# A change to a kernel

A Trainium2 kernel in Tile. Each change is traced through the code before it is run; then its result is given, and at the end why.

## The inputs

From the reference program:

~~~python
kernel_name = 'mk_macaron_d1_jaxref_r8_1a96ea'
~~~

The reference program's inputs, by name, type and shape:

~~~text
L0_attn_x: float32 [2, 1024, 128]
L0_attn_W_dkv: float32 [128, 32]
L0_attn_W_uk: float32 [32, 512]
L0_attn_W_uv: float32 [32, 512]
L0_attn_W_dq: float32 [128, 64]
L0_attn_W_uq: float32 [64, 512]
L0_attn_W_qr: float32 [64, 256]
L0_attn_W_kr: float32 [128, 32]
L0_attn_W_out: float32 [512, 128]
L0_attn_idx_wq: float32 [128, 256]
L0_attn_idx_wk: float32 [128, 64]
L0_attn_idx_w: float32 [4]
L0_attn_raw_delta: float32 [16]
L0_ffn_w_qkv: float32 [128, 384]
L0_ffn_w_o: float32 [128, 128]
L0_ffn_g1: float32 [128]
L0_ffn_b1: float32 [128]
L0_ffn_wg: float32 [128, 8]
L0_ffn_w1: float32 [8, 128, 512]
L0_ffn_bb1: float32 [8, 512]
L0_ffn_w2: float32 [8, 512, 128]
L0_ffn_bb2: float32 [8, 128]
L0_ffn_g2: float32 [128]
L0_ffn_b2: float32 [128]
~~~

## The kernel

This version passes the check below. Parts that the changes do not touch are left out, as marked.

~~~python
import math
from contextlib import ExitStack
import numpy as np
import concourse.bass as bass
import concourse.tile as tile
from concourse import mybir
from concourse.bass import ds, ts
from concourse.masks import make_identity
from concourse._compat import with_exitstack
F32 = mybir.dt.float32
BF16 = mybir.dt.bfloat16
I32 = mybir.dt.int32
U32 = mybir.dt.uint32
AF = mybir.ActivationFunctionType
ALU = mybir.AluOpType
AX = mybir.AxisListType
P = 128
B, L, D = 2, 1024, 128
NT = L // P
FH, FD = 16, 8
E, FF = 8, 512
NBLK = 15
NG = 4
H = 8
LW, NR = 64, 32
WIN = 79
SEG = P + WIN
ROW = 64
NEG = -1.0e30
SCALE_F = 1.0 / math.sqrt(FD)
SCALE_A = 96.0 ** -0.5
_C = {}
def _consts():
    cols = []
    def put(name, a):
        a = np.asarray(a, np.float64).reshape(P, -1).astype(np.float32)
        _C[name] = (sum(c.shape[1] for c in cols), a.shape[1])
        cols.append(a)
    p = np.arange(P)
    put("diag", np.where(p[None, :] > p[:, None], NEG, 0.0))
    put("tri", p[:, None] < p[None, :])
    _C["first"] = (0, sum(c.shape[1] for c in cols))
    theta = 1.0 / 10000.0 ** (2.0 * np.arange(16) / 32.0)
# ... lines 44 to 46 left out
    lo = (p % 32 < 16)[:, None]
    put("ra", np.stack([np.where(lo, np.cos(ra), -np.sin(ra)), np.where(lo, np.sin(ra), np.cos(ra))], 2))
    put("rb", np.stack([np.where(lo, -np.sin(ra), -np.cos(ra)), np.where(lo, np.cos(ra), -np.sin(ra))], 2))
    put("rm", (p % 16)[:, None] == np.arange(16)[None, :])
    for nm, pos in (("q", t), ("l", tl)):
        ang = pos[:, :, None] * theta
        put("c" + nm, np.cos(ang))
        put("s" + nm, np.sin(ang))
    a = p // H
    c = np.arange(WIN)
    selm = np.where((p[None, :] // NR) != (a % 4)[:, None], NEG, 0.0)
    locm = np.where((c[None, :] >= a[:, None]) & (c[None, :] <= a[:, None] + 63), 0.0, NEG)
    loc0 = np.where(np.broadcast_to(c[None, :] < LW, (P, WIN)), 0.0, NEG)
    put("mg", np.concatenate([selm, locm, selm, locm], 1))
    put("m0", np.concatenate([selm, loc0, selm, loc0], 1))
    _C["set"] = (0, sum(c.shape[1] for c in cols))
    put("t4", (p[:, None] % 4) == np.arange(4)[None, :])
    put("g4", (p[:, None] // 4) == np.arange(32)[None, :])
    put("io32", np.broadcast_to(np.arange(NR), (P, NR)))
    put("io8", np.broadcast_to(np.arange(8), (P, 8)))
    put("io8k", np.broadcast_to(np.tile(np.arange(8) * 128.0, 8), (P, 64)))
    e = np.arange(8)
    put("tri8", np.broadcast_to((e[None, :] < e[:, None]).reshape(-1), (P, 64)))
    put("blk", np.broadcast_to(np.repeat(np.arange(NBLK), 8), (P, NBLK * 8)))
    s = np.arange(96)
    cand = s[None, :] <= p[:, None] - LW
    fut = s[None, :] > np.maximum(p, 63)[:, None]
    put("k0", cand)
    put("f0", np.where(cand, 0.0, np.where(fut, -3.0e38, -3.3e38)))
    return np.concatenate(cols, 1)
_CST = _consts()
NC, NSET, NFST = _CST.shape[1], _C["set"][1], _C["first"][1]
@with_exitstack
def kernel_body(ctx: ExitStack, tc: tile.TileContext, x, W_dkv, W_uk, W_uv, W_dq, W_uq, W_qr, W_kr,
                        W_out, idx_wq, idx_wk, idx_w, raw_delta, w_qkv, w_o, g1, b1, wg, w1, bb1, w2, bb2,
                        g2, b2, cst, out, dbg=None):
    nc = tc.nc
    V, S, G, T, SP = nc.vector, nc.scalar, nc.gpsimd, nc.tensor, nc.sync
    def bc(ap, shape, *dims):
        for d_ in dims:
            ap = ap.unsqueeze(d_)
        return ap.broadcast_to(shape)
    def after(inst, last):
        tc.add_manual_dep(inst.ins, last.ins.name,
                          mybir.DependencyInfo(mybir.DependencyClass.Sync, mybir.DependencyReason.DATA), reason="group")
    c1 = ctx.enter_context(tc.tile_pool(name="c1", bufs=1))
    pb = ctx.enter_context(tc.tile_pool(name="pb", bufs=2))
    fa = ctx.enter_context(tc.tile_pool(name="fa", bufs=2))
    dr = ctx.enter_context(tc.tile_pool(name="dr", bufs=2, space=bass.MemoryType.DRAM))
    d1 = ctx.enter_context(tc.tile_pool(name="d1", bufs=1, space=bass.MemoryType.DRAM))
    ps = ctx.enter_context(tc.tile_pool(name="ps", bufs=2, space=bass.MemoryType.PSUM))
    BUFS = {"s": 4, "av": 1, "d": 2, "i": 1}
    def bank(tag, dt=F32, n=512):
        return ps.tile([P, n], dt, tag=tag, name="ps_" + tag, bufs=BUFS[tag])
    X = [pb.tile([P, NT, D], F32, tag="X", name=f"X{b}") for b in range(B)]
    def load_x(b, g):
        SP.dma_start(X[b][:, NG * g:NG * g + NG, :], x[b, 512 * g:512 * g + 512].rearrange("(i p) d -> p i d", p=P))
    load_x(0, 0)
    wqkv = fa.tile([P, 2 * D], F32, tag="rr", name="wqkv", bufs=1)
    SP.dma_start(wqkv, w_qkv[:, 0:2 * D])
    wv = c1.tile([P, D], F32, name="wv")
    SP.dma_start(wv, w_qkv[:, 2 * D:3 * D])
    first = fa.tile([P, 512], F32, tag="hT", name="first", bufs=1)
    SP.dma_start(first[:, 0:NFST], cst[:, 0:NFST])
    C = c1.tile([P, NC - NSET], F32, name="C")
    def cc(name):
        o, n = _C[name]
        return C[:, o - NSET:o - NSET + n]
    def rowb(src, n, name):
        t_ = c1.tile([P, n], F32, name=name)
        SP.dma_start(t_, src.partition_broadcast(P))
        return t_
    idf = c1.tile([P, P], F32, name="idf")
    make_identity(nc, idf)
    idb = c1.tile([P, P], BF16, name="idb")
    kst = c1.tile([P, FH // 2, L], BF16, name="kst")
    qz = [[c1.tile([P, 4, 512], BF16, name=f"qz{j}{n}") for n in range(2)] for j in range(2)]
    onesr = fa.tile([2, L], BF16, tag="oT", name="onesr", bufs=1)
    V.memset(onesr, 1.0)
    zt = fa.tile([P, D], F32, tag="xbT", name="zt")
# ... lines 127 to 133 left out
    qD = [d1.tile([2, 50, FH // 2, 512], BF16, name=f"qD{g}") for g in range(2)]
    kD = [d1.tile([2, 48, FH // 2, 512], BF16, name=f"kD{g}") for g in range(2)]
# ... lines 136 to 139 left out
    wqk = c1.tile([P, 2, D], F32, name="wqk")
# ... lines 141 to 143 left out
    diagb = c1.tile([P, P], BF16, name="diagb")
    trib = c1.tile([P, P], BF16, name="trib")
    V.tensor_copy(idb, idf)
    V.tensor_copy(diagb, first[:, 0:P])
    V.tensor_copy(trib, first[:, P:2 * P])
    VP = FH * 9
    Vt = [c1.tile([P, NT * VP + 23], F32, name=f"Vt{b}") for b in range(B)]
    for v_ in Vt:
        G.memset(v_, 1.0)
    load_x(0, 1)
    load_x(1, 0)
    load_x(1, 1)
    wo = c1.tile([P, D], F32, name="wo")
    SP.dma_start(wo, w_o)
    wgs = c1.tile([P, E], F32, name="wgs")
    SP.dma_start(wgs, wg)
    SP.dma_start(C, cst[:, NSET:NC])
    oneb = c1.tile([P, P], BF16, name="oneb")
# ... lines 162 to 167 left out
    xs = [[d1.tile([NBLK * P, D], F32, name=f"xs{b}{g}") for g in range(2)] for b in range(B)]
    ysl = [[d1.tile([NBLK * P, D], F32, name=f"ysl{b}{g}") for g in range(2)] for b in range(B)]
    for b in range(B):
        for g in range(2):
            SP.dma_start(xs[b][g].rearrange("(k p) d -> p k d", p=P), bc(zt, [P, NBLK, D], 1))
    mgb = c1.tile([P, 2 * SEG], BF16, name="mgb")
    m0b = c1.tile([P, 2 * SEG], BF16, name="m0b")
    WA = c1.tile([P, 288], F32, name="WA")
    WB = c1.tile([P, 288], F32, name="WB")
    iwq = c1.tile([P, 256], F32, name="iwq")
    iwk = c1.tile([P, 2, 64], F32, name="iwk")
    Wvo = c1.tile([P, 2, D], F32, name="Wvo")
    esc = d1.tile([E, P, D + 4], F32, name="esc")
    tabs = {}
    RM = c1.tile([64, NR // 2, 2, 16], F32, name="RM")
    for nm, n in (("q", NT), ("l", NT)):
        tabs[nm] = (c1.tile([P, n, 16], F32, name="ct" + nm), c1.tile([P, n, 16], F32, name="st" + nm))
    def setup(su):
        b1t = su.tile([32, P], F32, name="b1t")
        SP.dma_start(b1t, bb1.rearrange("e (c p) -> (e c) p", p=P))
        esb = su.tile([P, E, D + 4], F32, name="esb")
        for e in range(E):
            SP.dma_start(esb[:, e, 0:D], bb2[e].partition_broadcast(P))
        pt = bank("d")
        T.transpose(pt[:, 0:32], b1t, idf[0:32, 0:32])
        V.tensor_copy(esb[:, :, D:D + 4], pt[:, 0:32].rearrange("p (e c) -> p e c", c=4))
        SP.dma_start(esc.rearrange("e p c -> p e c"), esb)
        Cs = su.tile([P, NSET - NFST], F32, name="Cs")
        SP.dma_start(Cs, cst[:, NFST:NSET])
        def cs(name):
            o, n = _C[name]
            return Cs[:, o - NFST:o - NFST + n]
        G.tensor_copy(mgb, cs("mg"))
        G.tensor_copy(m0b, cs("m0"))
# ... lines 202 to 206 left out
        dlt = su.tile([P, 17], F32, name="dlt")
        V.memset(dlt, 0.0)
        SP.dma_start(dlt[:, 0:16], raw_delta.partition_broadcast(P))
        for j in range(4):
            SP.dma_start(dlt[16 * j:16 * j + 16, 16:17], raw_delta.unsqueeze(1))
        dl = su.tile([P, 17], F32, name="dl")
        S.activation(dl, dlt, AF.Exp, scale=-1.0)
        V.tensor_scalar(dl, dl, 1.0, None, ALU.add)
        V.reciprocal(dl, dl)
        cd = su.tile([P, 17], F32, name="cd")
        sd = su.tile([P, 17], F32, name="sd")
        pih = su.tile([P, 1], F32, name="pih")
        V.memset(pih, math.pi)
        S.activation(sd, dl, AF.Sin, scale=-2.0 * math.pi, bias=pih)
        S.activation(cd, dl, AF.Sin, scale=-math.pi)
        V.tensor_scalar(sd, sd, -1.0, None, ALU.mult)
        V.tensor_tensor(cd, cd, cd, ALU.mult)
        V.tensor_scalar(cd, cd, -2.0, 1.0, ALU.mult, ALU.add)
        va = su.tile([64, NR // 2, 2], F32, name="va")
        vb = su.tile([64, NR // 2, 2], F32, name="vb")
# ... lines 227 to 230 left out
        for nm, n in (("q", NT), ("l", NT)):
# ... lines 232 to 234 left out
            tm = su.tile([P, n, 16], F32, name="tm" + nm)
            tn = su.tile([P, n, 16], F32, name="tn" + nm)
# ... lines 237 to 242 left out
        wdq = su.tile([P, 64], F32, name="wdq")
        SP.dma_start(wdq, W_dq)
        wuq = su.tile([64, 512], F32, name="wuq")
        SP.dma_start(wuq, W_uq)
        wqr = su.tile([64, 512], F32, name="wqr")
        SP.dma_start(wqr[:, 0:256], W_qr)
        wuk = su.tile([32, 512], F32, name="wuk")
        SP.dma_start(wuk, W_uk)
        wuv = su.tile([32, 512], F32, name="wuv")
        SP.dma_start(wuv, W_uv)
        wou = su.tile([64, H, D], F32, name="wou")
        SP.dma_start(wou, W_out.rearrange("(h p) d -> p h d", p=64))
        pt = bank("d")
        T.transpose(pt[0:64, 0:P], wdq, idf)
        wdqT = su.tile([64, P], F32, name="wdqT")
        S.copy(wdqT, pt[0:64, 0:P])
        uqT = su.tile([64, H, 64], F32, name="uqT")
        pt = bank("d")
# ... lines 261 to 263 left out
        ukT = su.tile([64, H, 32], F32, name="ukT")
        uvT = su.tile([64, H, 32], F32, name="uvT")
        pt = bank("d")
# ... lines 267 to 271 left out
        pt = bank("d")
# ... lines 273 to 275 left out
        pt = bank("d")
        T.matmul(pt, wdqT, wqr, start=True, stop=True)
        S.copy(WA[:, 0:256], pt[:, 0:256])
        S.copy(WB[:, 0:256], pt[:, 256:512])
        pt = bank("d")
# ... lines 281 to 283 left out
    def norm(pairs, key, pool=fa):
        n = len(pairs)
        bs = pool.tile([P, 4, 6], F32, tag="bs" + key, name="bs", bufs=1)
        mv = pool.tile([P, 4, 2], F32, tag="mv" + key, name="mv", bufs=1)
        for k, (_, src) in enumerate(pairs):
            V.bn_stats(bs[:, k, :], src)
            V.bn_aggr(mv[:, k, :], bs[:, k, :])
        vr = pool.tile([P, 4], F32, tag="vr" + key, name="vr", bufs=1)[:, 0:n]
        y = pool.tile([P, 4], F32, tag="rs" + key, name="rs", bufs=1)[:, 0:n]
        t_ = pool.tile([P, 4], F32, tag="rt" + key, name="rt", bufs=1)[:, 0:n]
        V.tensor_scalar(vr, mv[:, 0:n, 1], 1e-5, None, ALU.add)
        V.tensor_scalar(y.bitcast(I32), vr.bitcast(I32), -0.5, 1597463007.0, ALU.mult, ALU.add)
        for _ in range(3):
# ... lines 297 to 300 left out
        for k, (dst, src) in enumerate(pairs):
            V.tensor_scalar(dst, src, mv[:, k, 0:1], y[:, k:k + 1], ALU.subtract, ALU.mult)
    def turned(dst, src4, tag):
        pt_ = bank(tag)
        for i in range(4):
            T.transpose(pt_[:, ts(i, P)], src4(i), idf)
        S.copy(dst, pt_)
    events, clock = {}, [0.0]
    def mark(*ev):
        events[ev] = clock[0]
    def interleave(gens):
        live = [[0.0, k, g, None] for k, g in enumerate(gens)]
# ... lines 313 to 324 left out
    class Attend:
        def __init__(self, a):
            self.a, self.b = a, a % 2
            self.h = pb.tile([P, NT, D], F32, tag="h", name=f"h{a}")
            self.on = {}
        def project(self, g):
            b, h = self.b, self.h
            norm([(h[:, i, :], X[b][:, i, :]) for i in range(NG * g, NG * g + NG)], "p")
            hT = fa.tile([P, 512], F32, tag="hT", name="hT", bufs=1)
            turned(hT, lambda i: h[:, NG * g + i, :], "s")
            yield 2.0
            for which in (1, 0):
                pp = bank("s")
                T.matmul(pp, wqk[:, which, :], hT, start=True, stop=True)
                sp = fa.tile([P, 3, 512], BF16, tag="sp", name="sp")
                rr = fa.tile([P, 512], F32, tag="rr", name="rr", bufs=1)
# ... lines 341 to 358 left out
        def keys(self, g, m0):
            for j in range(2):
                SP.dma_start(kst[64 * j:64 * j + 48, m0:m0 + 4, ts(g, 512)], kD[g][j, :, m0:m0 + 4, :])
        def maxima(self, n_):
# ... lines 363 to 365 left out
            mx = fa.tile([P, 2, 4, 4], F32, tag="mx", name="mx")
# ... lines 367 to 386 left out
            mm = fa.tile([P, 2, 16], BF16, tag="mm", name="mm")
            V.tensor_scalar(mm[:, 0, :], m1, -1.0, None, ALU.mult)
            V.scalar_tensor_tensor(mm[:, 1, :], m1, -1.0, mm[:, 0, :], ALU.mult, ALU.subtract)
            pt_ = bank("s", BF16, 1024)
            T.transpose(pt_[0:32, 0:P], mm.rearrange("p a h -> p (a h)"), idb)
            ms = fa.tile([32, P], BF16, tag="ms", name="ms")
            V.tensor_copy(ms, pt_[0:32, 0:P])
            for a in range(2):
                r = 64 * j + 48 + a
                SP.dma_start(q[r:r + 1].rearrange("p u (i t) -> p (u i) t", t=P), ms[16 * a:16 * a + 16, :])
            yield 0.5
        def weigh(self, n_):
            g, j_, m0 = n_ // 4, n_ % 2, 4 * (n_ % 4 // 2)
            q = qz[j_][n_ // 2 % 2]
            if g not in self.on:
                self.on[g] = fa.tile([P, 4, FH, FD], F32, tag="on", name="on", bufs=2)
            on = self.on[g]
            av = bank("av")
            nk = 4 * g + 4
            for j in range(nk):
                off = max(0, j - 4 * g) * P
                n = 512 - off
                per = 512 // n if n != 384 else 1
                prs = []
                for u0 in range(0, 4, per):
                    st = bank("s")
                    for u in range(per):
                        T.matmul(st[:, u * n:(u + 1) * n], kst[:, m0 + u0 + u, ts(j, P)], q[:, u0 + u, off:512],
                                 start=True, stop=True)
                    pr = fa.tile([P, 512], F32, tag="pr", name="pr", bufs=PRB)
                    last = S.activation(pr[:, 0:per * n], st[:, 0:per * n], AF.Exp, scale=SCALE_F)
                    if j >= 4 * g:
                        v_ = pr[:, 0:per * n].rearrange("p (u n) -> p u n", n=n)[:, :, 0:P]
                        last = G.affine_select(v_, v_, [[0, per], [1, P]], ALU.is_ge, 0.0, base=0,
                                               channel_multiplier=-1)
                    for u in range(per):
                        prs.append(pr[:, u * n:(u + 1) * n])
                    if u0 + per < 4:
                        yield COST["wg"]
                for u in range(4):
                    hh = 2 * (m0 + u) + j_
                    m_ = T.matmul(av[32 * u:32 * u + 32, off:512], Vt[self.b][:, VP * j + 9 * hh:VP * j + 9 * hh + 32], prs[u],
                                  start=(j == 0), stop=(j == nk - 1))
                    if u == 0:
                        after(m_, last)
                yield COST["wg"]
            oT = fa.tile([P, 512], F32, tag="oT", name="oT", bufs=1)
            S.copy(oT, av)
            po = bank("s")
            for il in range(4):
                T.transpose(po[:, ts(il, P)], oT[:, ts(il, P)], idf)
            pv = po.rearrange("p (i h c) -> p i h c", h=4, c=32)
            rz = fa.tile([P, 4, 4, 1], F32, tag="rz", name="rz")
            V.reciprocal(rz, pv[:, :, :, 8:9])
            h1 = 2 * m0 + j_
            V.tensor_tensor(on[:, :, h1:h1 + 7:2, :], pv[:, :, :, 0:8], rz.broadcast_to([P, 4, 4, FD]), ALU.mult)
            yield 0.5
        def close(self, g):
            h4, on = self.h[:, NG * g:NG * g + NG, :], self.on[g]
            oTn = fa.tile([P, 512], F32, tag="oTn", name="oTn", bufs=1)
            turned(oTn, lambda il: on[:, il].rearrange("p h d -> p (h d)"), "s")
            pw = bank("s")
            for il in range(4):
                T.matmul(pw[:, ts(il, P)], oTn[:, ts(il, P)], wo, start=True, stop=True)
            hp = fa.tile([P, 4, D], F32, tag="hp", name="hp", bufs=1)
            V.tensor_tensor(hp, pw.rearrange("p (i d) -> p i d", d=D), h4, ALU.add)
            norm([(hp[:, il, :], hp[:, il, :]) for il in range(4)], "c")
            V.tensor_tensor(hp, hp, bc(g1b, [P, 4, D], 1), ALU.mult)
            V.tensor_tensor(h4, hp, bc(b1b, [P, 4, D], 1), ALU.add)
    class Experts:
        def __init__(self, att, g):
            self.b, self.g, self.h = att.b, g, att.h[:, NG * g:NG * g + NG, :]
            self.xs, self.ysl = xs[att.b][g], ysl[att.b][g]
        def gate(self):
            h = self.h
            hT1 = fa.tile([P, 512], F32, tag="oTn", name="hT1", bufs=1)
            turned(hT1, lambda i: h[:, i, :], "s")
            pg = bank("s")
            for i in range(NG):
                T.matmul(pg[:, ts(i, E)], hT1[:, ts(i, P)], wgs, start=True, stop=True)
            lg = fa.tile([P, NG, E], F32, tag="lg", name="lg", bufs=1)
            V.tensor_copy(lg.rearrange("p i e -> p (i e)"), pg[:, 0:NG * E])
            self.lt = lt = fa.tile([P, NG, 8], F32, tag="lt", name="lt", bufs=1)
            ix = fa.tile([P, NG, 8], U32, tag="ix", name="ix", bufs=1)
            for i in range(NG):
                V.max(lt[:, i, :], lg[:, i, :])
                V.max_index(ix[:, i, :], lt[:, i, :], lg[:, i, :])
            fx = fa.tile([P, NG, 2], F32, tag="fx", name="fx", bufs=1)
            V.tensor_copy(fx, ix[:, :, 0:2])
            self.oh = oh = fa.tile([P, 2, NG, E], F32, tag="oh", name="oh", bufs=1)
            for k in range(2):
                V.tensor_tensor(oh[:, k], bc(cc("io8"), [P, NG, E], 1), fx[:, :, k:k + 1].broadcast_to([P, NG, E]),
                                ALU.is_equal)
            self.ab = ab = fa.tile([P, NG + 1, E], BF16, tag="ab", name="ab", bufs=1)
            V.memset(ab[:, NG, :], 0.0)
            V.tensor_tensor(ab[:, 0:NG, :], oh[:, 0], oh[:, 1], ALU.add)
        def route(self):
            h, oh, ab, lt = self.h, self.oh, self.ab, self.lt
            NE = NG * E
            pc = bank("s")
            T.matmul(pc[:, 0:NE + E], trib, ab.rearrange("p i e -> p (i e)"), start=True, stop=False)
            for i in range(NG):
                T.matmul(pc[:, E * (i + 1):NE + E], oneb, bc(ab[:, i, :], [P, NG - i, E], 1), start=False,
                         stop=(i == NG - 1))
            cn = fa.tile([P, NE + E], F32, tag="cn", name="cn", bufs=1)
            V.tensor_copy(cn, pc[:, 0:NE + E])
            g8 = fa.tile([P, E, 8], F32, tag="g8", name="g8", bufs=1)
            nb = fa.tile([P, E], F32, tag="nb", name="nb", bufs=1)
            sb = fa.tile([P, E], F32, tag="sb", name="sb", bufs=1)
            V.tensor_tensor(g8, bc(cn[:, NE:NE + E], [P, E, 8], 2), cc("io8k").rearrange("p (e k) -> p e k", k=8),
                            ALU.is_gt)
            V.tensor_reduce(nb, g8, AX.X, ALU.add)
            V.tensor_tensor(g8, bc(nb, [P, E, 8], 1), cc("tri8").rearrange("p (e k) -> p e k", k=8), ALU.mult)
            V.tensor_reduce(sb, g8, AX.X, ALU.add)
            V.tensor_tensor(nb, nb, sb, ALU.add)
            V.tensor_scalar(sb, sb, float(P), None, ALU.mult)
            cn3 = cn[:, 0:NE].rearrange("p (i e) -> p i e", e=E)
            V.tensor_tensor(cn3, cn3, bc(sb, [P, NG, E], 1), ALU.add)
            self.sl = sl = pb.tile([P, 2, NG], I32, tag="sl", name="sl")
            slf = fa.tile([P, 2, NG], F32, tag="slf", name="slf", bufs=1)
            V.tensor_tensor(oh, oh, bc(cn3, [P, 2, NG, E], 1), ALU.mult)
            V.tensor_reduce(slf, oh, AX.X, ALU.add)
            V.tensor_copy(sl, slf)
            be = fa.tile([P, NBLK, E], F32, tag="be", name="be", bufs=1)
            self.bi = bi = pb.tile([P, NBLK], I32, tag="bi", name="bi")
            bf = fa.tile([P, NBLK], F32, tag="bf", name="bf", bufs=1)
            V.tensor_tensor(be, bc(nb, [P, NBLK, E], 1), cc("blk").rearrange("p (k e) -> p k e", e=E), ALU.is_le)
            V.tensor_reduce(bf, be, AX.X, ALU.add)
            V.tensor_scalar(bi, bf, float(E - 1), None, ALU.min)
            for i in range(NG):
                for k in range(2):
                    G.indirect_dma_start(out=self.xs, out_offset=bass.IndirectOffsetOnAxis(ap=sl[:, k, i:i + 1], axis=0),
                                         in_=h[:, i, :], in_offset=None)
            self.wt = wt = pb.tile([P, NG, 2], F32, tag="wt", name="wt")
            V.tensor_tensor(wt[:, :, 0], lt[:, :, 1], lt[:, :, 0], ALU.subtract)
            S.activation(wt[:, :, 1], wt[:, :, 0], AF.Exp)
            V.tensor_scalar(wt[:, :, 0], wt[:, :, 1], 1.0, None, ALU.add)
            V.reciprocal(wt[:, :, 0], wt[:, :, 0])
            V.tensor_tensor(wt[:, :, 1], wt[:, :, 1], wt[:, :, 0], ALU.mult)
        def load(self, kb):
            ev = SP.value_load(self.bi[0:1, kb:kb + 1], min_val=0, max_val=E - 1)
            xb = fa.tile([P, D], F32, tag="xb", name="xb", bufs=4)
            SP.dma_start(xb, self.xs[ts(kb, P), :])
            ew1 = fa.tile([P, FF], F32, tag="ew1", name="ew1", bufs=EWB)
            SP.dma_start(ew1, w1[ds(ev, 1)].rearrange("e p f -> p (e f)"))
            eb = fa.tile([P, D + 4], F32, tag="eb", name="eb", bufs=4)
            SP.dma_start(eb, esc[ds(ev, 1)].rearrange("e p c -> p (e c)"))
            ew2 = fa.tile([P, 4, D], F32, tag="ew2", name="ew2", bufs=EWB)
            SP.dma_start(ew2, w2[ds(ev, 1)].rearrange("e (c p) d -> p (e c) d", p=P))
            return kb, xb, ew1, ew2, eb
        def blocks(self, groups):
            tag = "s"
            loads = [self.load(kb) for kb in groups[0]]
            for n, grp in enumerate(groups):
                cur = loads
                loads = [self.load(kb) for kb in groups[n + 1]] if n + 1 < len(groups) else []
                xts, phs = [], []
                for kb, xb, ew1, ew2, eb in cur:
                    pt_ = bank(tag)
                    T.transpose(pt_[:, 0:P], xb, idf)
                    xbT = fa.tile([P, P], F32, tag="xbT", name="xbT")
                    V.tensor_copy(xbT, pt_[:, 0:P])
                    xts.append(xbT)
                yield 1.0
                for (kb, xb, ew1, ew2, eb), xbT in zip(cur, xts):
                    ph = bank(tag)
                    for c in range(4):
                        lm = T.matmul(ph[:, ts(c, P)], ew1[:, ts(c, P)], xbT, start=True, stop=True)
                    phs.append(ph)
                gls = []
                for k, (kb, xb, ew1, ew2, eb) in enumerate(cur):
                    gl = fa.tile([P, 4, P], F32, tag="gl", name="gl", bufs=2)
                    for c in range(4):
                        a_ = S.activation(gl[:, c, :], phs[k][:, ts(c, P)], AF.Gelu_apprx_tanh,
                                          bias=eb[:, D + c:D + c + 1])
                        if k == 0:
                            after(a_, lm)
                    gls.append(gl)
                yield COST["ex1"]
                for (kb, xb, ew1, ew2, eb), gl in zip(cur, gls):
                    py = bank(tag)
                    for c in range(4):
                        T.matmul(py[:, 0:D], gl[:, c, :], ew2[:, c, :], start=(c == 0), stop=(c == 3))
                    yb = fa.tile([P, D], F32, tag="yb", name="yb")
                    V.tensor_tensor(yb, py[:, 0:D], eb[:, 0:D], ALU.add)
                    SP.dma_start(self.ysl[ts(kb, P), :], yb)
                yield COST["ex2"]
        def combine(self):
            h, wt, sl = self.h, self.wt, self.sl
            hh = fa.tile([P, NG, D], F32, tag="hp", name="hh", bufs=1)
            for i in range(NG):
                yk = []
                for k in range(2):
                    y_ = fa.tile([P, D], F32, tag=f"yk{k}", name="yk")
                    G.indirect_dma_start(out=y_, out_offset=None, in_=self.ysl,
                                         in_offset=bass.IndirectOffsetOnAxis(ap=sl[:, k, i:i + 1], axis=0))
                    yk.append(y_)
                V.scalar_tensor_tensor(hh[:, i, :], yk[0], wt[:, i, 0:1], h[:, i, :], ALU.mult, ALU.add)
                V.scalar_tensor_tensor(hh[:, i, :], yk[1], wt[:, i, 1:2], hh[:, i, :], ALU.mult, ALU.add)
            norm([(hh[:, i, :], hh[:, i, :]) for i in range(NG)], "e")
            V.tensor_tensor(hh, hh, bc(g2b, [P, NG, D], 1), ALU.mult)
            V.tensor_tensor(hh, hh, bc(b2b, [P, NG, D], 1), ALU.add)
            return hh
    outv = out.rearrange("b (i p) d -> b p i d", p=P)
    atts = {}
    def scores_stream(batches):
        k = 0
        for a in batches:
            if a >= 2:
                yield ("M", a - 2, 3)
                yield ("X", a - 2, 1)
            atts[a] = at = Attend(a)
            for g in range(2):
                if a >= 2 and g:
                    yield ("M", a - 2, 7)
                yield from at.project(g)
                for n in range(NG * g, NG * g + NG):
                    if k >= 8 and n in (0, 2):
                        yield ("W", k - 3 if n == 0 else k - 3)
                    if n == 0 or n == 2:
                        at.keys(0, 2 * n)
                    if n == 4:
                        at.keys(1, 0)
                        at.keys(1, 4)
                    if k >= 4:
                        yield ("W", k - 4)
                    yield from at.maxima(n)
                    mark("Q", k)
                    k += 1
    def weigh_stream(batches):
        k = 0
        for a in batches:
            for n in range(8):
                yield ("Q", k)
                if n % 4 == 0 and k >= 8:
                    yield ("C", k // 4 - 2)
                yield 2.0
                yield from atts[a].weigh(n)
                mark("W", k)
                k += 1
    def expert_stream(batches):
        c = 0
        for a in batches:
            for g in range(2):
                yield ("W", 4 * c + 3)
                at = atts[a]
                at.close(g)
                mark("C", c)
                yield 9.0
                m_ = Experts(at, g)
                m_.gate()
                yield 5.0
                m_.route()
                yield 20.0
                yield from m_.blocks([range(k, min(k + 2, NBLK)) for k in range(0, NBLK, 2)])
                hh = m_.combine()
                xg = X[at.b][:, NG * g:NG * g + NG, :]
                if a < 2:
                    V.tensor_tensor(xg, hh, xg, ALU.add)
                else:
                    V.tensor_tensor(hh, hh, xg, ALU.add)
                    SP.dma_start(outv[at.b, :, NG * g:NG * g + NG, :], hh)
                yield 10.0
                mark("X", a, g)
                c += 1
    tab = [d1.tile([L, NR, ROW], F32, name=f"tab{b}") for b in range(B)]
    qd = [d1.tile([L, H, 96], F32, name=f"qd{b}") for b in range(B)]
    od = [d1.tile([L, H, 33], F32, name=f"od{b}") for b in range(B)]
    class Middle:
        def __init__(self, md):
            self.md = md
            self.QB = md.tile([P, NT, P], F32, name="QB", bufs=1)
            G.memset(self.QB, 0.0)
            self.KLT = md.tile([P, L], F32, name="KLT", bufs=1)
            self.kiT = md.tile([P, L], F32, name="kiT", bufs=1)
            self.xT = {}
        def rotate(self, dst, src, ct, st, n):
            md = self.md
            ta = md.tile([P, 9, 2, 16], F32, tag="rta", name="rta", bufs=1)[:, 0:n]
            tb = md.tile([P, 9, 2, 16], F32, tag="rtb", name="rtb", bufs=1)[:, 0:n]
            V.tensor_tensor(ta, src, bc(ct, [P, n, 2, 16], 1, 1), ALU.mult)
            for j in range(2):
                V.tensor_tensor(tb[:, :, j, :], src[:, :, 1 - j, :], bc(st, [P, n, 16], 1), ALU.mult)
            V.tensor_tensor(dst[:, :, 0, :], ta[:, :, 0, :], tb[:, :, 0, :], ALU.subtract)
            V.tensor_tensor(dst[:, :, 1, :], ta[:, :, 1, :], tb[:, :, 1, :], ALU.add)
        def front(self, b, i0, n):
            md, Xb, KLT, kiT = self.md, X[b], self.KLT, self.kiT
            na = md.tile([P, 2, 288], F32, tag="na", name="na", bufs=1)
            mu = md.tile([P, 2, 288], F32, tag="mu", name="mu", bufs=1)
            xns = [md.tile([P, D], F32, tag="xn", name="xn") for _ in range(n)]
            norm([(xns[u], Xb[:, i0 + u, :]) for u in range(n)], "m", md)
            for u in range(n):
                i = i0 + u
                xT = self.xT[b, i] = md.tile([P, P], F32, tag="xT", name="xT", bufs=4)
# ... lines 681 to 694 left out
            for u in range(n):
# ... lines 696 to 698 left out
                qr = md.tile([P, H, 96], F32, tag="qr", name="qr", bufs=1)
                kl = md.tile([P, 2, 64], F32, tag="kl", name="kl", bufs=1)
# ... lines 701 to 703 left out
                rs_ = md.tile([P, 9, 2, 16], F32, tag="rs_", name="rs_", bufs=1)
# ... lines 705 to 710 left out
                mu2 = md.tile([P, 2, 32], F32, tag="mu2", name="mu2", bufs=1)
# ... lines 712 to 714 left out
                muT = md.tile([64, P], F32, tag="muT", name="muT", bufs=1)
                V.tensor_copy(muT, pm_[0:64, 0:P])
                for a in range(2):
                    tr = md.tile([P, 16, ROW], F32, tag="tr", name="tr", bufs=1)
# ... lines 719 to 729 left out
        def index(self, b, i):
            md, kiT = self.md, self.kiT
            W = 96 if i == 0 else P * i + 64
# ... lines 733 to 735 left out
            qi = md.tile([P, 2, P], F32, tag="qi", name="qi", bufs=1)
            S.copy(qi.rearrange("p k c -> p (k c)"), pi[:, 0:256])
            acc = md.tile([P, L], F32, tag="acc", name="acc", bufs=1)
            for hh in range(4):
                r = 64 * (hh % 2)
                for k0 in range(0, W, 512):
# ... lines 742 to 744 left out
                    R = md.tile([P, 512], F32, tag="R", name="R", bufs=1)
# ... lines 746 to 758 left out
            iu = md.tile([P, NR], U32, tag="iu", name="iu")
            for r in range(4):
                v8 = md.tile([P, 8], F32, tag="v8", name="v8")
# ... lines 762 to 766 left out
            fi = md.tile([P, NR], F32, tag="fi", name="fi")
            V.scalar_tensor_tensor(fi, iu, float(NR), cc("io32"), ALU.mult, ALU.add)
            f4 = md.tile([P, 4, NR], F32, tag="f4", name="f4", bufs=1)
# ... lines 770 to 772 left out
            ia = md.tile([P, 32], I32, tag="ia", name="ia", bufs=4)
# ... lines 774 to 776 left out
        def gather(self, b, i):
            md, ia = self.md, self.ias[b, i]
            Gh = [md.tile([P, 16, ROW], F32, tag="Gt", name="Gt", bufs=3) for _ in range(2)]
            tabf = tab[b][0:P * (i + 1)].rearrange("l r c -> (l r) c")
            for k in range(32):
                G.indirect_dma_start(out=Gh[k // 16][:, k % 16, :], out_offset=None, in_=tabf,
                                     in_offset=bass.IndirectOffsetOnAxis(ap=ia[:, k:k + 1], axis=0))
            return Gh
        def attend(self, b, i):
# ... lines 786 to 789 left out
            ql = md.tile([P, NT, 64], F32, tag="ql", name="ql", bufs=1)
# ... lines 791 to 797 left out
            qsT = md.tile([P, 8, P], F32, tag="qsT", name="qsT", bufs=1)
            for a in range(2):
                turned(qsT[:, 4 * a:4 * a + 4, :].rearrange("p k c -> p (k c)"), lambda k: qb[:, 4 * a + k, :], "d")
            qlT = md.tile([P, 4, P], F32, tag="qlT", name="qlT", bufs=1)
            turned(qlT.rearrange("p k c -> p (k c)"), lambda k: ql[:, 2 * k:2 * k + 2, :].rearrange("p k c -> p (k c)"), "d")
            vl = md.tile([WIN, 8, 32], F32, tag="vl", name="vl", bufs=1)
            tv = tab[b][0:1, 0, 32:64]
            RS = NR * ROW
# ... lines 806 to 812 left out
            os_ = md.tile([P, 8, 33], F32, tag="os_", name="os_", bufs=1)
            for kp in range(4):
# ... lines 815 to 818 left out
                KT = md.tile([P, 4, P], F32, tag="KT", name="KT", bufs=1)
# ... lines 820 to 832 left out
                mx2 = md.tile([P, 2], F32, tag="mx2", name="mx2")
# ... lines 834 to 836 left out
                pe = md.tile([P, 2, SEG], F32, tag="pe", name="pe", bufs=1)
# ... lines 838 to 844 left out
                pT = md.tile([P, 2, P], F32, tag="pT", name="pT", bufs=1)
                V.tensor_copy(pT.rearrange("p u c -> p (u c)"), pp[:, 0:256])
                pL = md.tile([WIN, 2, P], F32, tag="pL", name="pL", bufs=1)
# ... lines 848 to 859 left out
            oi = md.tile([P, H, 33], F32, tag="oi", name="oi", bufs=1)
            SP.dma_start(oi, od[b][ts(i, P)])
            rz = md.tile([P, H, 1], F32, tag="rz2", name="rz2")
            V.reciprocal(rz, oi[:, :, 32:33])
            on = md.tile([P, H, 32], F32, tag="on2", name="on2", bufs=1)
# ... lines 865 to 868 left out
            onT = md.tile([P, 2, P], F32, tag="onT", name="onT", bufs=1)
# ... lines 870 to 878 left out
    def setup_stream():
        yield 20.0
        with tc.tile_pool(name="su", bufs=1) as su:
            setup(su)
        mid.append(Middle(ctx.enter_context(tc.tile_pool(name="md", bufs=2, reuse_waits="tile"))))
        mark("S")
    def index_stream(batches):
        yield ("S",)
        k = 0
        for b in batches:
            for i in range(0, NT, 2):
                yield ("X", b, i // 4)
                if b != batches[0]:
                    yield ("M", batches[0], min(i + 2, 7))
                yield from mid[0].front(b, i, 2)
                for u in range(2):
                    if k >= 3:
                        yield ("G", batches[(k - 3) // 8], (k - 3) % 8)
                    yield from mid[0].index(b, i + u)
                    mark("I", b, i + u)
                    k += 1
    def attend_stream(batches):
        yield ("S",)
        for b in batches:
            for i in range(NT):
                yield ("I", b, i)
                yield from mid[0].attend(b, i)
    PRB, EWB = 5, 4
    COST = {"mx": 0.8, "wg": 0.8, "ex1": 4.0, "ex2": 2.0, "kp": 8.0}
    ab = [0, 1] if dbg else [0, 1, 2, 3]
    streams = [setup_stream(), scores_stream(ab), weigh_stream(ab), expert_stream(ab)]
    if dbg != "ffn":
# ... lines 911 to 915 left out
_INS = ['L0_attn_x', 'L0_attn_W_dkv', 'L0_attn_W_uk', 'L0_attn_W_uv', 'L0_attn_W_dq', 'L0_attn_W_uq', 'L0_attn_W_qr',
# ... lines 917 to 919 left out
_OUTS = [((2, 1024, 128), 'float32')]
def kernel(**inputs):
    import numpy as _np
    import concourse.bacc as _bacc
    import concourse.tile as _tile
    from concourse import mybir as _mybir
    from concourse.bass_utils import run_bass_kernel_spmd as _run
    nc = _bacc.Bacc("TRN2", target_bir_lowering=False, num_devices=1)
    arrays, args = {}, []
    for name in _INS:
        a = _np.ascontiguousarray(inputs[name])
        arrays[f"in_{name}_dram"] = a
        args.append(nc.dram_tensor(f"in_{name}_dram", a.shape, _mybir.dt.from_np(a.dtype), kind="ExternalInput").ap())
    arrays["in_cst_dram"] = _CST
    args.append(nc.dram_tensor("in_cst_dram", _CST.shape, _mybir.dt.from_np(_CST.dtype), kind="ExternalInput").ap())
    for i, (shape, dtype) in enumerate(_OUTS):
        dt = _mybir.dt.from_np(_np.dtype(dtype))
        args.append(nc.dram_tensor(f"out_{i}_dram", shape, dt, kind="ExternalOutput").ap())
# ... lines 938 to 943 left out
~~~

## The check

Each version is built for the chip and then run in the instruction-level simulator with its race detector on. The run must end, and the outputs must be finite and agree with the reference within bounds. A version can fail by a data race, a semaphore race, a deadlock, NaN or inf, wrong values, a read of memory that it has not written, or a refusal by the build. The simulator fills memory that was never written with NaN and refuses most reads of bytes that still belong to an earlier tile. Tile gives a tile its slot at its first write; tiles of one tag take their slots in the order in which the code first writes them, while other ready work may be reordered; a deadlock over slots is found when the kernel is built.

## Change 1, to the kernel above

~~~diff
--- before.py
+++ after.py
@@ -39,6 +39,7 @@
     p = np.arange(P)
     put("diag", np.where(p[None, :] > p[:, None], NEG, 0.0))
     put("tri", p[:, None] < p[None, :])
+    put("diagt", np.where(p[None, :] < p[:, None], NEG, 0.0))
     _C["first"] = (0, sum(c.shape[1] for c in cols))
     theta = 1.0 / 10000.0 ** (2.0 * np.arange(16) / 32.0)
     t = np.arange(NT)[None, :] * P + p[:, None]
@@ -63,6 +64,7 @@
     put("t4", (p[:, None] % 4) == np.arange(4)[None, :])
     put("g4", (p[:, None] // 4) == np.arange(32)[None, :])
     put("io32", np.broadcast_to(np.arange(NR), (P, NR)))
+    put("eid", p // 3)
     put("io8", np.broadcast_to(np.arange(8), (P, 8)))
     put("io8k", np.broadcast_to(np.tile(np.arange(8) * 128.0, 8), (P, 64)))
     e = np.arange(8)
@@ -95,7 +97,8 @@
     dr = ctx.enter_context(tc.tile_pool(name="dr", bufs=2, space=bass.MemoryType.DRAM))
     d1 = ctx.enter_context(tc.tile_pool(name="d1", bufs=1, space=bass.MemoryType.DRAM))
     ps = ctx.enter_context(tc.tile_pool(name="ps", bufs=2, space=bass.MemoryType.PSUM))
-    BUFS = {"s": 4, "av": 1, "d": 2, "i": 1}
+    BUFS = {"s": 3, "e": 1, "av": 1, "d": 2, "i": 1}
+    EXPLN = "natural_log_exp_and_others"
     def bank(tag, dt=F32, n=512):
         return ps.tile([P, n], dt, tag=tag, name="ps_" + tag, bufs=BUFS[tag])
     X = [pb.tile([P, NT, D], F32, tag="X", name=f"X{b}") for b in range(B)]
@@ -137,6 +140,7 @@
     for g in range(2):
         for j in range(2):
             SP.dma_start(qD[g][j, 48:50].rearrange("r m (a t) -> (r m) a t", a=2), bc(zb[0:16, 0:256], [16, 2, 256], 1))
+    S.preload_act_table_set(EXPLN)
     wqk = c1.tile([P, 2, D], F32, name="wqk")
     for k in range(2):
         V.tensor_copy(wqk[:, k, :].rearrange("p (j d m) -> p j d m", j=2, d=FD),
@@ -146,6 +150,8 @@
     V.tensor_copy(idb, idf)
     V.tensor_copy(diagb, first[:, 0:P])
     V.tensor_copy(trib, first[:, P:2 * P])
+    diagt = c1.tile([P, P], BF16, name="diagt")
+    V.tensor_copy(diagt, first[:, 2 * P:3 * P])
     VP = FH * 9
     Vt = [c1.tile([P, NT * VP + 23], F32, name=f"Vt{b}") for b in range(B)]
     for v_ in Vt:
@@ -177,21 +183,21 @@
     iwq = c1.tile([P, 256], F32, name="iwq")
     iwk = c1.tile([P, 2, 64], F32, name="iwk")
     Wvo = c1.tile([P, 2, D], F32, name="Wvo")
-    esc = d1.tile([E, P, D + 4], F32, name="esc")
+    ebs = c1.tile([3 * E, FF + D], BF16, name="ebs")
     tabs = {}
     RM = c1.tile([64, NR // 2, 2, 16], F32, name="RM")
     for nm, n in (("q", NT), ("l", NT)):
         tabs[nm] = (c1.tile([P, n, 16], F32, name="ct" + nm), c1.tile([P, n, 16], F32, name="st" + nm))
     def setup(su):
-        b1t = su.tile([32, P], F32, name="b1t")
-        SP.dma_start(b1t, bb1.rearrange("e (c p) -> (e c) p", p=P))
-        esb = su.tile([P, E, D + 4], F32, name="esb")
-        for e in range(E):
-            SP.dma_start(esb[:, e, 0:D], bb2[e].partition_broadcast(P))
-        pt = bank("d")
-        T.transpose(pt[:, 0:32], b1t, idf[0:32, 0:32])
-        V.tensor_copy(esb[:, :, D:D + 4], pt[:, 0:32].rearrange("p (e c) -> p e c", c=4))
-        SP.dma_start(esc.rearrange("e p c -> p e c"), esb)
+        bbt = su.tile([E, FF + D], F32, name="bbt")
+        SP.dma_start(bbt[:, 0:FF], bb1)
+        SP.dma_start(bbt[:, FF:FF + D], bb2)
+        bsp = su.tile([E, 3, FF + D], BF16, name="bsp")
+        V.tensor_copy(bsp[:, 0, :], bbt)
+        V.tensor_tensor(bbt, bbt, bsp[:, 0, :], ALU.subtract)
+        V.tensor_copy(bsp[:, 1, :], bbt)
+        V.tensor_tensor(bsp[:, 2, :], bbt, bsp[:, 1, :], ALU.subtract)
+        SP.dma_start(ebs, bsp)
         Cs = su.tile([P, NSET - NFST], F32, name="Cs")
         SP.dma_start(Cs, cst[:, NFST:NSET])
         def cs(name):
@@ -412,13 +418,11 @@
                     st = bank("s")
                     for u in range(per):
                         T.matmul(st[:, u * n:(u + 1) * n], kst[:, m0 + u0 + u, ts(j, P)], q[:, u0 + u, off:512],
-                                 start=True, stop=True)
+                                 start=True, stop=(j < 4 * g))
+                        if j >= 4 * g:
+                            T.matmul(st[:, u * n:u * n + P], idb, diagt, start=False, stop=True)
                     pr = fa.tile([P, 512], F32, tag="pr", name="pr", bufs=PRB)
                     last = S.activation(pr[:, 0:per * n], st[:, 0:per * n], AF.Exp, scale=SCALE_F)
-                    if j >= 4 * g:
-                        v_ = pr[:, 0:per * n].rearrange("p (u n) -> p u n", n=n)[:, :, 0:P]
-                        last = G.affine_select(v_, v_, [[0, per], [1, P]], ALU.is_ge, 0.0, base=0,
-                                               channel_multiplier=-1)
                     for u in range(per):
                         prs.append(pr[:, u * n:(u + 1) * n])
                     if u0 + per < 4:
@@ -444,8 +448,8 @@
         def close(self, g):
             h4, on = self.h[:, NG * g:NG * g + NG, :], self.on[g]
             oTn = fa.tile([P, 512], F32, tag="oTn", name="oTn", bufs=1)
-            turned(oTn, lambda il: on[:, il].rearrange("p h d -> p (h d)"), "s")
-            pw = bank("s")
+            turned(oTn, lambda il: on[:, il].rearrange("p h d -> p (h d)"), "e")
+            pw = bank("e")
             for il in range(4):
                 T.matmul(pw[:, ts(il, P)], oTn[:, ts(il, P)], wo, start=True, stop=True)
             hp = fa.tile([P, 4, D], F32, tag="hp", name="hp", bufs=1)
@@ -460,8 +464,8 @@
         def gate(self):
             h = self.h
             hT1 = fa.tile([P, 512], F32, tag="oTn", name="hT1", bufs=1)
-            turned(hT1, lambda i: h[:, i, :], "s")
-            pg = bank("s")
+            turned(hT1, lambda i: h[:, i, :], "e")
+            pg = bank("e")
             for i in range(NG):
                 T.matmul(pg[:, ts(i, E)], hT1[:, ts(i, P)], wgs, start=True, stop=True)
             lg = fa.tile([P, NG, E], F32, tag="lg", name="lg", bufs=1)
@@ -483,7 +487,7 @@
         def route(self):
             h, oh, ab, lt = self.h, self.oh, self.ab, self.lt
             NE = NG * E
-            pc = bank("s")
+            pc = bank("e")
             T.matmul(pc[:, 0:NE + E], trib, ab.rearrange("p i e -> p (i e)"), start=True, stop=False)
             for i in range(NG):
                 T.matmul(pc[:, E * (i + 1):NE + E], oneb, bc(ab[:, i, :], [P, NG - i, E], 1), start=False,
@@ -512,7 +516,10 @@
             bf = fa.tile([P, NBLK], F32, tag="bf", name="bf", bufs=1)
             V.tensor_tensor(be, bc(nb, [P, NBLK, E], 1), cc("blk").rearrange("p (k e) -> p k e", e=E), ALU.is_le)
             V.tensor_reduce(bf, be, AX.X, ALU.add)
-            V.tensor_scalar(bi, bf, float(E - 1), None, ALU.min)
+            V.tensor_scalar(bf, bf, float(E - 1), None, ALU.min)
+            V.tensor_copy(bi, bf)
+            self.be = bsel = pb.tile([3 * E, NBLK], BF16, tag="bsel", name="bsel")
+            V.tensor_scalar(bsel, bf[0:3 * E, :], cc("eid")[0:3 * E, :], None, ALU.is_equal)
             for i in range(NG):
                 for k in range(2):
                     G.indirect_dma_start(out=self.xs, out_offset=bass.IndirectOffsetOnAxis(ap=sl[:, k, i:i + 1], axis=0),
@@ -523,54 +530,59 @@
             V.tensor_scalar(wt[:, :, 0], wt[:, :, 1], 1.0, None, ALU.add)
             V.reciprocal(wt[:, :, 0], wt[:, :, 0])
             V.tensor_tensor(wt[:, :, 1], wt[:, :, 1], wt[:, :, 0], ALU.mult)
-        def load(self, kb):
+        def load1(self, kb):
             ev = SP.value_load(self.bi[0:1, kb:kb + 1], min_val=0, max_val=E - 1)
-            xb = fa.tile([P, D], F32, tag="xb", name="xb", bufs=4)
+            xb = fa.tile([P, D], F32, tag="xb", name="xb", bufs=2)
             SP.dma_start(xb, self.xs[ts(kb, P), :])
-            ew1 = fa.tile([P, FF], F32, tag="ew1", name="ew1", bufs=EWB)
+            ew1 = fa.tile([P, FF], F32, tag="ew1", name="ew1", bufs=2)
             SP.dma_start(ew1, w1[ds(ev, 1)].rearrange("e p f -> p (e f)"))
-            eb = fa.tile([P, D + 4], F32, tag="eb", name="eb", bufs=4)
-            SP.dma_start(eb, esc[ds(ev, 1)].rearrange("e p c -> p (e c)"))
-            ew2 = fa.tile([P, 4, D], F32, tag="ew2", name="ew2", bufs=EWB)
+            return kb, ev, xb, ew1
+        def load2(self, ev):
+            ew2 = fa.tile([P, 4, D], F32, tag="ew2", name="ew2", bufs=2)
             SP.dma_start(ew2, w2[ds(ev, 1)].rearrange("e (c p) d -> p (e c) d", p=P))
-            return kb, xb, ew1, ew2, eb
+            return ew2
         def blocks(self, groups):
-            tag = "s"
-            loads = [self.load(kb) for kb in groups[0]]
-            for n, grp in enumerate(groups):
-                cur = loads
-                loads = [self.load(kb) for kb in groups[n + 1]] if n + 1 < len(groups) else []
-                xts, phs = [], []
-                for kb, xb, ew1, ew2, eb in cur:
-                    pt_ = bank(tag)
+            order = [kb for grp in groups for kb in grp]
+            nxt = self.load1(order[0])
+            for grp in groups:
+                hbs, evs = [], []
+                for kb in grp:
+                    _, ev, xb, ew1 = nxt
+                    if kb + 1 < NBLK:
+                        nxt = self.load1(kb + 1)
+                    evs.append(ev)
+                    pt_ = bank("e")
                     T.transpose(pt_[:, 0:P], xb, idf)
                     xbT = fa.tile([P, P], F32, tag="xbT", name="xbT")
                     V.tensor_copy(xbT, pt_[:, 0:P])
-                    xts.append(xbT)
-                yield 1.0
-                for (kb, xb, ew1, ew2, eb), xbT in zip(cur, xts):
-                    ph = bank(tag)
+                    ph = bank("e")
+                    sel = self.be[:, kb:kb + 1].broadcast_to([3 * E, P])
                     for c in range(4):
-                        lm = T.matmul(ph[:, ts(c, P)], ew1[:, ts(c, P)], xbT, start=True, stop=True)
-                    phs.append(ph)
-                gls = []
-                for k, (kb, xb, ew1, ew2, eb) in enumerate(cur):
-                    gl = fa.tile([P, 4, P], F32, tag="gl", name="gl", bufs=2)
+                        T.matmul(ph[:, ts(c, P)], ew1[:, ts(c, P)], xbT, start=True, stop=False)
+                        T.matmul(ph[:, ts(c, P)], ebs[:, ts(c, P)], sel, start=False, stop=True)
+                    hb = fa.tile([P, FF], F32, tag="hb", name="hb", bufs=HBB)
+                    last = S.copy(hb, ph)
+                    hbs.append(hb)
+                    yield COST["ex1"]
+                ew2 = self.load2(evs[0])
+                for hb in hbs:
+                    a_ = S.activation(hb, hb, AF.Gelu_apprx_tanh)
+                    after(a_, last)
+                after(S.preload_act_table_set(EXPLN), a_)
+                yield 2.0
+                for n, (kb, hb) in enumerate(zip(grp, hbs)):
+                    w2b = ew2
+                    if n + 1 < len(hbs):
+                        ew2 = self.load2(evs[n + 1])
+                    py = bank("e")
                     for c in range(4):
-                        a_ = S.activation(gl[:, c, :], phs[k][:, ts(c, P)], AF.Gelu_apprx_tanh,
-                                          bias=eb[:, D + c:D + c + 1])
-                        if k == 0:
-                            after(a_, lm)
-                    gls.append(gl)
-                yield COST["ex1"]
-                for (kb, xb, ew1, ew2, eb), gl in zip(cur, gls):
-                    py = bank(tag)
-                    for c in range(4):
-                        T.matmul(py[:, 0:D], gl[:, c, :], ew2[:, c, :], start=(c == 0), stop=(c == 3))
+                        T.matmul(py[:, 0:D], hb[:, ts(c, P)], w2b[:, c, :], start=(c == 0), stop=False)
+                    T.matmul(py[:, 0:D], self.be[:, kb:kb + 1].broadcast_to([3 * E, P]), ebs[:, FF:FF + D],
+                             start=False, stop=True)
                     yb = fa.tile([P, D], F32, tag="yb", name="yb")
-                    V.tensor_tensor(yb, py[:, 0:D], eb[:, 0:D], ALU.add)
+                    V.tensor_copy(yb, py[:, 0:D])
                     SP.dma_start(self.ysl[ts(kb, P), :], yb)
-                yield COST["ex2"]
+                    yield COST["ex2"]
         def combine(self):
             h, wt, sl = self.h, self.wt, self.sl
             hh = fa.tile([P, NG, D], F32, tag="hp", name="hh", bufs=1)
@@ -638,7 +650,7 @@
                 yield 5.0
                 m_.route()
                 yield 20.0
-                yield from m_.blocks([range(k, min(k + 2, NBLK)) for k in range(0, NBLK, 2)])
+                yield from m_.blocks([range(k, k + 5) for k in range(0, NBLK, 5)])
                 hh = m_.combine()
                 xg = X[at.b][:, NG * g:NG * g + NG, :]
                 if a < 2:
@@ -903,8 +915,8 @@
             for i in range(NT):
                 yield ("I", b, i)
                 yield from mid[0].attend(b, i)
-    PRB, EWB = 5, 4
-    COST = {"mx": 0.8, "wg": 0.8, "ex1": 4.0, "ex2": 2.0, "kp": 8.0}
+    PRB, HBB = 5, 6
+    COST = {"mx": 0.8, "wg": 0.8, "ex1": 3.5, "ex2": 2.0, "kp": 8.0}
     ab = [0, 1] if dbg else [0, 1, 2, 3]
     streams = [setup_stream(), scores_stream(ab), weigh_stream(ab), expert_stream(ab)]
     if dbg != "ffn":
~~~

### Trace

1. The hunks, in order.
 - `_consts`: `put("diagt")` goes before the `first` mark. `put("eid", p // 3)` goes after the `set` mark.
 - `BUFS`: tag `s` goes 4 to 3, and a new tag `e` has 1. `EXPLN` names a table set.
 - `S.preload_act_table_set(EXPLN)` appears once early.
 - `diagt` is a bf16 [128,128] tile copied from `first[:, 2P:3P]`.
 - DRAM `esc` gives way to SBUF `ebs`, [24,640] bf16. `setup` builds it through `bbt` and `bsp`.
 - `weigh`: `affine_select` goes, and a second matmul adds `diagt` in PSUM.
 - `close`, `gate`, `route`: banks move from `s` to `e`.
 - `route`: `bf` is clamped, then copied to `bi`. New `bsel` is [24,15] bf16.
 - `load` splits into `load1` (`xb`, `ew1`, 2 slots each) and `load2` (`ew2`, 2 slots).
 - `blocks` is rewritten: groups of 5, `hb` with 6 slots, bias by matmul.
 - Constants: `EWB` goes, `HBB` = 6.

2. Constant offsets. `diag` holds 0:128, `tri` 128:256, `diagt` 256:384, so NFST is 384. The `first` tile is 512 wide and its DMA writes 0:384, so the copy from 256:384 reads written bytes. `cs` subtracts NFST and `cc` subtracts NSET, both computed. `eid` is one column past `set`, so `cc("eid")` lies in `C`, which `SP.dma_start(C, cst[:, NSET:NC])` fills. Closed.

3. Is the mask oriented correctly? `st` has keys on partitions and queries on columns, because `kst` is the stationary operand. `diagt` is NEG where column < row, that is, query before key. The removed select kept column - partition >= 0, the same set. The matmul computes `idb.T @ diagt = diagt`. Both operands are bf16 with K=128. The product 0 × -1e30 is a finite zero. Exp of about -3.5e29 gives 0.

4. Which columns get the mask? For j = 4g, n=512 and the mask covers 0:128. For j = 4g+1, n=384, per=1, again 0:128. For j = 4g+2, n=256, per=2: 0:128 and 256:384. For j = 4g+3, n=128, per=4: all four ranges. These match the old `[:, :, 0:P]` view.

5. Can `start=True` for u=1 spoil u=0? The Trainium skill's PSUM page says a first matmul clears the whole bank's bits on the 32-partition quadrants it writes, but not its data, and a later non-first write adds only where bits are set. Order at n=128 is: u=0 score (start), u=0 mask (add), u=1 score (start), u=1 mask (add). Each add follows its own start directly, and u=0 receives nothing later. For j < 4g, `stop=True` stays and no add is issued. The sums survive.

6. The removed Pool select was the last writer of `pr` on diagonal blocks, and `last` pointed to it. Now `last` is the activation, the only writer of `pr`, and `after(m_, last)` on u=0 waits for it. No reader depends on the removed instruction.

7. PSUM space: 3+1+1+2+1 = 8 banks, each tile 2 KiB. It fits exactly.

8. Can tag `e` with one slot block itself? All its users are in `expert_stream`. In `close`, `turned` writes, `S.copy` reads, then `pw` is written and read into `hp`. `gate` and `route` follow the same pattern. In `blocks`, `pt_` is read by `V.tensor_copy(xbT...)` before `ph` is written. `ph` is read by `S.copy(hb, ph)` before the yield and the next `pt_`. `py` is read by `V.tensor_copy(yb...)`. Every earlier holder has its final reader in code before the next first write, so there is no cycle.

9. Tag `s` at three slots. In `weigh`, `st` is written and read before any yield. `project` and `maxima` are partly left out, so how many banks they hold across a yield is not visible. The printed users hold one at a time. This remains a residual uncertainty, not a finding.

10. Bias splitting. `bsp[:,0]` = bf16(b), `bbt` becomes the residue, `bsp[:,1]` = bf16(residue), `bsp[:,2]` = the remaining residue. The three sum to nearly fp32 precision. `dma_start(ebs, bsp)` sends [8,3,640] into [24,640]. Flattened order maps (e,s) to row 3e+s, which equals `eid = p // 3`. The shapes differ in rank, but both count 15,360 elements in the same order. Both sides step partitions only in dim 0, as the DMA page requires. The `ms` transfer in `maxima` also pairs different ranks, [16,128] into [1,16,128].

11. Is `bsel` right? `nb` comes from the all-ones matmul's counts, so it is equal on every partition, and so is `bf`. `bf` is clamped to 7 before the comparison. For expert 5, rows 15, 16 and 17 become 1. The scalar pointer is [24,1] fp32 starting at partition 0, as `bf[0:24]` does. `bi` receives the same clamped integers.

12. Bias matmul shapes. `ebs[:, ts(c,P)]` is [24,128], `sel` is [24,128] with step 0, output [128,128]: row f is b1[128c+f] for all tokens. That matches `ph` from `ew1`. For c=1, the start clears bits of the bank, but c=0 is finished by then. For `py`, stationary `sel` [24,128] with moving `ebs[:,512:640]` gives b2 in each token row. The start is c=0 only and the bias matmul stops the group. Does step 0 make an illegal stationary? The TensorE page puts column steps from -1,023 to 1,024 within fast weight load. All operands start at partition 0.

13. Slots in `blocks`. Before kb=0, `nxt` holds slot 0. At kb=0, `load1(1)` takes slot 1. At kb=1, `load1(2)` needs slot 0, whose readers (transpose 0 and `ph` matmuls 0) are already written. At kb=4, `load1(5)` crosses the group. At kb=14 no load is issued and block 14 is already in `nxt`. A group holds five `hb` in six slots. The next group's second `hb` waits for `py` matmuls already issued, and those need `ew2` loads placed earlier on SP. `ew2`: `evs[0]`, then `evs[n+1]` before use of n, so two are live; the third waits for block 0's matmuls. It drains.

14. Register lifetime: `ev` now lives until `load2`, so five values plus the prefetched one are live on SP, against a shorter life before. The Trainium skill does not say how many registers SP has. Six is modest, but it is the weaker point.

15. `after(a_, last)` makes Gelu wait on an earlier ACT copy, and `after(preload, a_)` points backward too. No forward edge exists. `hb` in place is elementwise with equal ranges. The shared set has exp; its remaining contents do not matter, because the ScalarE page says the back end loads tables before activations needing them. The preload builder's return value is not visible.

16. Space. `fa` loses 4096+4096+4096+1024+2112 = 15,424 bytes and gains 12,288. `c1` gains 1280+256 and a few bytes. `su` grows by 6400-4736 = 1664. The net worst case is a few hundred bytes, and the full total cannot be formed.

17. Weighing. The riskiest new access is the bias accumulation into `ph` and `py`, closed by `start` appearing only at each range's first matmul. No printed line yields a fault. Register pressure, the preload call and hidden holders of `s` remain. The forecast is a pass.

Verdict before the run: it passes the check (chance of passing: 80 in 100).

### Result

The version passed the check.

## Why change 1 passed

A near version deadlocked:

~~~text
DeadlockException: Deadlock detected!
Tile ab_6906 (needed by I-6907, InstMemset from kernel.py::481) is waiting for a slot of tag 'ab' (without tag= or offset=, a tile's tag is its name) of pool 'fa' (bufs=1); all of that tag's slots are held by ab_3604.
Tile xb_1957 (needed by I-1958, InstDMACopy from kernel.py::529) is waiting for a slot of tag 'xb' (without tag= or offset=, a tile's tag is its name) of pool 'fa' (bufs=4); all of that tag's slots are held by xb_1632, xb_1649, xb_1799, xb_1816.
Tile ps_e_1685 (needed by I-1686, InstMatmult from kernel.py::554) is waiting for a slot of tag 'e' of pool 'ps' (bufs=1); all of that tag's slots are held by ps_e_1680.
[cut]
~~~

From that version to this one (the hunks that bear on the fault; 9 others are left out):

~~~diff
--- before.py
+++ after.py
@@ -524,52 +531,57 @@
             V.reciprocal(wt[:, :, 0], wt[:, :, 0])
             V.tensor_tensor(wt[:, :, 1], wt[:, :, 1], wt[:, :, 0], ALU.mult)
-        def load(self, kb):
+        def load1(self, kb):
             ev = SP.value_load(self.bi[0:1, kb:kb + 1], min_val=0, max_val=E - 1)
-            xb = fa.tile([P, D], F32, tag="xb", name="xb", bufs=4)
+            xb = fa.tile([P, D], F32, tag="xb", name="xb", bufs=2)
             SP.dma_start(xb, self.xs[ts(kb, P), :])
-            ew1 = fa.tile([P, FF], F32, tag="ew1", name="ew1", bufs=EWB)
+            ew1 = fa.tile([P, FF], F32, tag="ew1", name="ew1", bufs=2)
             SP.dma_start(ew1, w1[ds(ev, 1)].rearrange("e p f -> p (e f)"))
-            eb = fa.tile([P, D + 4], F32, tag="eb", name="eb", bufs=4)
-            SP.dma_start(eb, esc[ds(ev, 1)].rearrange("e p c -> p (e c)"))
-            ew2 = fa.tile([P, 4, D], F32, tag="ew2", name="ew2", bufs=EWB)
+            return kb, ev, xb, ew1
+        def load2(self, ev):
+            ew2 = fa.tile([P, 4, D], F32, tag="ew2", name="ew2", bufs=2)
             SP.dma_start(ew2, w2[ds(ev, 1)].rearrange("e (c p) d -> p (e c) d", p=P))
-            return kb, xb, ew1, ew2, eb
+            return ew2
         def blocks(self, groups):
-            tag = "e"
-            loads = [self.load(kb) for kb in groups[0]]
-            for n, grp in enumerate(groups):
-                cur = loads
-                loads = [self.load(kb) for kb in groups[n + 1]] if n + 1 < len(groups) else []
-                xts, phs = [], []
-                for kb, xb, ew1, ew2, eb in cur:
-                    pt_ = bank(tag)
+            order = [kb for grp in groups for kb in grp]
+            nxt = self.load1(order[0])
+            for grp in groups:
+                hbs, evs = [], []
+                for kb in grp:
+                    _, ev, xb, ew1 = nxt
+                    if kb + 1 < NBLK:
+                        nxt = self.load1(kb + 1)
+                    evs.append(ev)
+                    pt_ = bank("e")
                     T.transpose(pt_[:, 0:P], xb, idf)
                     xbT = fa.tile([P, P], F32, tag="xbT", name="xbT")
                     V.tensor_copy(xbT, pt_[:, 0:P])
-                    xts.append(xbT)
-                yield 1.0
-                for (kb, xb, ew1, ew2, eb), xbT in zip(cur, xts):
-                    ph = bank(tag)
+                    ph = bank("e")
+                    sel = self.be[:, kb:kb + 1].broadcast_to([3 * E, P])
                     for c in range(4):
-                        lm = T.matmul(ph[:, ts(c, P)], ew1[:, ts(c, P)], xbT, start=True, stop=True)
-                    phs.append(ph)
-                gls = []
-                for k, (kb, xb, ew1, ew2, eb) in enumerate(cur):
-                    gl = fa.tile([P, 4, P], F32, tag="gl", name="gl", bufs=2)
+                        T.matmul(ph[:, ts(c, P)], ew1[:, ts(c, P)], xbT, start=True, stop=False)
+                        T.matmul(ph[:, ts(c, P)], ebs[:, ts(c, P)], sel, start=False, stop=True)
+                    hb = fa.tile([P, FF], F32, tag="hb", name="hb", bufs=HBB)
+                    last = S.copy(hb, ph)
+                    hbs.append(hb)
+                    yield COST["ex1"]
+                ew2 = self.load2(evs[0])
+                for hb in hbs:
+                    a_ = S.activation(hb, hb, AF.Gelu_apprx_tanh)
+                    after(a_, last)
+                after(S.preload_act_table_set(EXPLN), a_)
+                yield 2.0
+                for n, (kb, hb) in enumerate(zip(grp, hbs)):
+                    w2b = ew2
+                    if n + 1 < len(hbs):
+                        ew2 = self.load2(evs[n + 1])
+                    py = bank("e")
                     for c in range(4):
-                        a_ = S.activation(gl[:, c, :], phs[k][:, ts(c, P)], AF.Gelu_apprx_tanh,
-                                          bias=eb[:, D + c:D + c + 1])
-                        if k == 0:
-                            after(a_, lm)
-                    gls.append(gl)
-                yield COST["ex1"]
-                for (kb, xb, ew1, ew2, eb), gl in zip(cur, gls):
-                    py = bank(tag)
-                    for c in range(4):
-                        T.matmul(py[:, 0:D], gl[:, c, :], ew2[:, c, :], start=(c == 0), stop=(c == 3))
+                        T.matmul(py[:, 0:D], hb[:, ts(c, P)], w2b[:, c, :], start=(c == 0), stop=False)
+                    T.matmul(py[:, 0:D], self.be[:, kb:kb + 1].broadcast_to([3 * E, P]), ebs[:, FF:FF + D],
+                             start=False, stop=True)
                     yb = fa.tile([P, D], F32, tag="yb", name="yb")
-                    V.tensor_tensor(yb, py[:, 0:D], eb[:, 0:D], ALU.add)
+                    V.tensor_copy(yb, py[:, 0:D])
                     SP.dma_start(self.ysl[ts(kb, P), :], yb)
-                yield COST["ex2"]
+                    yield COST["ex2"]
         def combine(self):
             h, wt, sl = self.h, self.wt, self.sl
@@ -639,5 +651,5 @@
                 m_.route()
                 yield 20.0
-                yield from m_.blocks([range(k, min(k + 2, NBLK)) for k in range(0, NBLK, 2)])
+                yield from m_.blocks([range(k, k + 5) for k in range(0, NBLK, 5)])
                 hh = m_.combine()
                 xg = X[at.b][:, NG * g:NG * g + NG, :]
@@ -904,6 +916,6 @@
                 yield ("I", b, i)
                 yield from mid[0].attend(b, i)
-    PRB, EWB = 5, 4
-    COST = {"mx": 0.8, "wg": 0.8, "ex1": 4.0, "ex2": 2.0, "kp": 8.0}
+    PRB, HBB = 5, 6
+    COST = {"mx": 0.8, "wg": 0.8, "ex1": 3.5, "ex2": 2.0, "kp": 8.0}
     ab = [0, 1] if dbg else [0, 1, 2, 3]
     streams = [setup_stream(), scores_stream(ab), weigh_stream(ab), expert_stream(ab)]
~~~

The tightest place is tag `e`, which has one slot: `BUFS = {"s": 3, "e": 1, ...}`. In `blocks`, `last = S.copy(hb, ph)` reads `ph` into SBUF before the next `bank("e")` is written. Likewise `V.tensor_copy(xbT, pt_[:, 0:P])` and `V.tensor_copy(yb, py[:, 0:D])` drain their banks, so no bank release depends on a later holder of `e`.

The near version wrote two `ph` banks per group of two before either was read. It then tied the first Gelu by `if k == 0: after(a_, lm)`, where `lm` is the last matmul of the second `ph`. The first bank could be freed only after that Gelu, Gelu waited for `lm`, and `lm` needed the bank. The message shows the matmul's `ps_e_1685` waiting while `ps_e_1680` holds the only `e` slot. It does not name the `after` edge, so that half is read from the code. The `xb` and `ab` waits are likely followers: the loads run ahead and the next group's `gate` comes later.

Here Gelu works on `hb`, and `after(a_, last)` points back to a copy. Five `hb` per group fit `HBB` = 6. The original kernel had the same two-bank form, but tag `s` with four slots protected it. The slot rule comes from the message and the task's statement of the check.

The trace in hindsight. The forecast was right. Step 8 decided it, by following each holder of `e` to its reader; steps 13 and 15 closed the `hb` slots and the added edges. The byte sums in step 16 recount correctly: 15,424 lost against 12,288 gained in `fa`, and 6400 against 4736 in `su`. The pass settles, for build and simulator, the doubts over registers in step 14, the preload call in step 15, space in step 16 and the hidden holders of `s` in step 9. Step 9 rested on left-out lines, and step 11 on the left-out fill of `oneb`. The registers and table loads on a chip were not run.

To carry over. When PSUM users move to a tag with fewer slots, count the banks a loop writes before it reads the first, and include manual edges such as `after(a_, lm)` that make a bank's reader wait for a later bank's writer.
